# A change to a kernel

A Trainium2 kernel in raw Bass. Each change is traced through the code before it is run; then its result is given, and at the end why.

## The inputs

From the reference program:

~~~python
kernel_name = 'mk_adaln_ffn_d2_seqx_r4_fa6ca3'
~~~

The reference program's inputs, by name, type and shape:

~~~text
x: float32 [4, 512, 512]
cond_2048: float32 [4, 512]
L0_cond_W_ih: float32 [512, 1536]
L0_cond_W_hh: float32 [512, 1536]
L0_cond_b_ih: float32 [1536]
L0_cond_b_hh: float32 [1536]
L0_ffn_weight: float32 [512, 512]
L0_ffn_lora_A: float32 [8, 16, 512]
L0_ffn_lora_B: float32 [8, 512, 16]
L0_ffn_router_w: float32 [8, 512]
L1_ffn_gate_w: float32 [8, 512]
L1_ffn_gate_b: float32 [8]
L1_ffn_w1: float32 [8, 1024, 512]
L1_ffn_b1: float32 [8, 1024]
L1_ffn_w2: float32 [8, 512, 512]
L1_ffn_b2: float32 [8, 512]
~~~

## The kernel

This version passes the check below. Parts that the changes do not touch are left out, as marked.

~~~python
import numpy as np
import concourse.bass as bass
from concourse import mybir
from contextlib import ExitStack
F32 = mybir.dt.float32
F16 = mybir.dt.float16
I32 = mybir.dt.int32
U32 = mybir.dt.uint32
AX = mybir.AxisListType.X
ACT = mybir.ActivationFunctionType
ALU = mybir.AluOpType
B, T, D = 4, 512, 512
P = 128
K = D // P
TB = 64
NB = T // TB
N = B * TB
G3 = 3 * K
E = 8
RANK = 16
HALF = (K * 2 * D + K * D) // 2
UPW = K * 2 * D
WIDTH = 1024
PER = 5
CUTS = tuple(HALF * i // PER for i in range(PER + 1))
GIB = G3 * N
LORA_SCALE = 32.0 / RANK
GROUP = 3
AS, WS = 16.0, 64.0
PS = AS * WS
FT = P
FB = T // FT
# ... lines 33 to 42 stand in the diff
HELD_AT = (NT - HELD) * P
def ring(f):
    return LAST_RING if f == FB - 1 else 2
def loads(f, j):
    if f < FB - 1:
        return f * (ODD if j % 2 else EVEN) + j // 2 + 1
    return (FB - 1) * (EVEN, ODD, 0, 0)[j % LAST_RING] + j // LAST_RING + 1
VISITS = (0, 0, 7, 6, 5, 1, 4, 3, 2)
NV = len(VISITS)
WINDOW = {1: (0, 8), 2: (8, 14), 3: (22, 14), 4: (36, 14), 5: (50, 14), 6: (64, 21), 7: (85, 21), 8: (106, 21)}
PARTS = ((0, 0), (1, 0), (0, 1))
UP = [(half, k, w, a) for half in range(2) for k in range(K) for w, a in PARTS + ((None, None),) * (k == K - 1)]
DOWN = [(k, w, a) for k in range(K) for w, a in PARTS]
UP_HALF = DOWN + [(None, None, None)]
LOW = [(k, w, a) for k in range(K) for w, a in PARTS]
GI = [(k, w, a) for k in range(K) for w, a in PARTS]
BASE = [(o, k, w, a) for o in range(K) for k in range(K) for w, a in PARTS]
SAMPLE = [(b, k, w, a) for k in range(K) for b in (0, 1) for w, a in PARTS] + \
         [(b, k, w, a) for b in (2, 3) for k in range(K) for w, a in PARTS]
BASE_CUT = {2: (0, 8), 3: (8, 16), 4: (16, 24), 5: (24, 26), 6: (26, 34), 7: (34, 38), 8: (38, 43), 9: (43, 48)}
SAMPLE_CUT = {12: (0, 6), 13: (6, 12), 14: (12, 18), 16: (18, 25), 17: (25, 30), 18: (30, 36), 19: (36, 42),
# ... lines 64 to 79 stand in the diff
EARLY_BASE = [(o, k, w, a) for o in (0, 1, 3, 2) for k in range(K) for w, a in PARTS]
EARLY_CUT = {0: (0, 3), 2: (3, 12), 3: (12, 21), 4: (21, 30), 5: (30, 34), 6: (34, 39), 7: (39, 44), 8: (44, 48)}
RW = P + E
RANKS = 96
GRID_CHAIN = 2 + K
GRID_START = (4, 26, 50, 82)
GRID_DVE = {s + at: (b, j) for b, s in enumerate(GRID_START) for j, at in enumerate((0, 1, 4, 8, 12, 16))}
GRID_ABS = {s + 2 + 4 * k: (b, k) for b, s in enumerate(GRID_START) for k in range(K)}
GRID_HAT = {s + 3 + 4 * k: (b, k) for b, s in enumerate(GRID_START) for k in range(K)}
X_LO = [s + q for s in (13, 31, 40, 56, 67, 91) for q in range(2)]
L0_AT = (10, 24, 44, 65)
L0_LO = {10: (0, 0), 11: (0, 1), 24: (1, 0), 25: (1, 1), 44: (2, 0), 45: (2, 1), 65: (3, None)}
TURN_AT = {s: (b, j) for b, at in enumerate(((67, 68, 69, 70), (74, 75, 78, 79), (86, 87, 90, 91), (101, 102, 104, 105)))
           for j, s in enumerate(at)}
GW_AT = {s + k: (b, k) for b, s in enumerate((71, 80, 92, 106)) for k in range(K)}
GW_HI, B1_AT, B2_AT, TRI_AT = 110, 109, 106, 113
OTHER = {0, 1, GW_HI + 1, B2_AT + 1, TRI_AT, *GRID_DVE, *X_LO, *L0_LO}
MOE_AT = [s for s in range(FT) if s not in OTHER][:2 * E * PER]
MOE_HI = {s - 1: c for c, s in enumerate(MOE_AT)}
MOE_LO = {s: c for c, s in enumerate(MOE_AT)}
assert len(MOE_AT) == 2 * E * PER
MOE_STORE = {MOE_AT[n * PER + PER - 1]: n for n in range(2 * E)}
MOE_LOAD = {s + (2 if n in (6, 10, 11, 12, 13) else 3): n + 2 for s, n in MOE_STORE.items() if n + 2 < 2 * E}
X_LOAD = {2: 2, 16: 3, 35: 4, 42: 5, 59: 6, 69: 7}
L0_LOAD = {3: 0, 17: 1, 38: 2, 57: 3}
GRID_LOAD = {7: 1, 39: 2, 66: 3}
GI_STORE = {19: (2, 0), 26: (2, 1), 32: (3, 0), 40: (3, 1), 45: (4, 0), 51: (4, 1), 78: (6, 0), 86: (6, 1), 96: (7, 0),
# ... lines 107 to 128 left out
def adaln_ffn_kernel(nc, x, h0, grid, w_ih, w_hh, b_ih, b_hh, w_base, lora_a, lora_b, w_router,
# ... lines 130 to 136 left out
    with ctx:
# ... lines 138 to 152 left out
        hxs = sb("hxs", [P, 2, 2, K, B, FT], F16)
        xr = sb("xr", [P, K, B, FT], F32)
        x1 = sb("x1", [P, K, B, FT], F32)
        x1s = sb("x1s", [P, 2, K, B, FT], F16)
# ... lines 157 to 269 left out
        got = [[[unit(i).bitcast(F32) for i in GOT_UNITS[b]] for b in range(B)] for _ in range(FB - 1)] + \
# ... lines 271 to 275 left out
        back = [[bank[0], bank[1], bank[2], bank_l[1]]] * 2 + [[bank_l[0], bank_l[1], bank_l[0], bank_l[1]]]
# ... lines 277 to 300 left out
        names = """
            const_in bias_in gate_bias_in h0_in bias_row_in b2_in mix_zero l0_in x_in grid_in block_in row_stored zeroed rows_zero
            setup_dve zero_set const_set warm wih_hi whh_hi b2_hi b1_mm b1_hi l0_hi wih_split whh_split b1_split b2_split l0_split moe_lo moe_hi
            bias_zero bi_sum bi_ready bias_hi bias_row h_hi h_new h_ready gates_mm now_in rz_pre n_pre rz_done n_done gru_chain h_kept
# ... lines 305 to 312 left out
        S = {n: sem(n) for n in names}
# ... lines 314 to 342 left out
        def _(sp):
# ... lines 344 to 393 left out
            for s in range(FT):
                if s in PUT:
                    sp.wait_ge(S["h_ready"], s + 1)
# ... lines 397 to 458 left out
            def load_rows(f, j):
                if f or j > 1:
                    sp.wait_ge(S["xt_mm"], f * NT + max(j - 1, 0))
                sp.dma_start(xg[j % 2], x_rows[j * P:(j + 1) * P]).then_inc(rows_in[j % 2], 16)
# ... lines 463 to 471 left out
                    sp.wait_ge(S["out_stored"], 32 * (f - 1))
                if q == 0 and f == 0:
                    sp.wait_ge(S["l0_split"], 4)
                    sp.wait_ge(S["x_split"], NB)
                sp.dma_start(sums[f][:, :, :, q * TB:(q + 1) * TB], x[2 * f + q].rearrange("p k (b t) -> p k b t", b=B)
                             ).then_inc(S["block_in"], 16)
            def store_out(f, q):
                sp.wait_ge(S["final_done"], (f + 1) * B)
                sp.dma_start(out[2 * f + q].rearrange("p k (b t) -> p k b t", b=B), sums[f][:, :, :, q * TB:(q + 1) * TB]
                             ).then_inc(S["out_stored"], 16)
            def store_last(f):
                for k in range(K):
                    sp.wait_ge(S["half_done"], (6, 6, 7, 8)[k])
                    for q in range(2):
                        sp.dma_start(out[2 * f + q, :, k].rearrange("p (b t) -> p b t", b=B),
                                     sums[f][:, k, :, q * TB:(q + 1) * TB]).then_inc(S["out_stored"], 16)
            def load_head(f, s):
                g = f + 1
                if s < 2:
                    load_block(f, s)
                if 4 <= s < 16:
                    j, n = (s - 4) // 6, (s - 4) % 6
                    if n < K:
                        load_up(f, j, n)
                    else:
                        load_down(f, j, n - K)
                if 16 <= s < 19:
# ... lines 499 to 507 stand in the diff
                if j == 0 and u < 2 and f:
                    store_out(f - 1, u)
                if j == NT - 2 and u >= 4 and g == FB - 1:
                    load_block(g, u - 4)
                if u == 0 and 1 <= j < NT - 1:
                    load_up(f, j + 1, K - 1)
                if u == 0 and j in (7, 9, 11) and g + 1 < FB:
                    gi_load(2 * g + 2, 0, (j - 7) // 2)
                if u in (1, 2) and j >= 2:
                    load_down(f, j, u - 1)
                if u == 1 and j >= 2:
                    store_y(f, j - 2)
                if u == 2 and j + 2 < NT:
                    load_rows(f, j + 2)
                if u >= 3 and j + 2 < NT:
                    load_up(f, j + 2, u - 3)
            for f in range(FB - 1):
                for s in range(20):
                    sp.wait_ge(S["h_ready"], (f + 1) * FT + s + 1)
# ... lines 527 to 533 stand in the diff
            f = FB - 1
            for b in range(B):
                sp.wait_ge(gathered[b], f * 32)
            for j in range(2):
                for n in range(K):
                    load_up(f, j, n)
                for n in range(2):
                    load_down(f, j, n)
            sp.wait_ge(S["h_ready"], FB * FT + 1)
            for j in range(2, LAST_RING):
                for n in range(K):
                    load_up(f, j, n)
                for n in range(2):
                    load_down(f, j, n)
                store_out(f - 1, j - 2)
            sp.wait_ge(S["scattered"], FB * B * 2 * 16)
            for j in range(NT):
                if 4 <= j + 2 < NT:
                    load_rows(f, j + 2)
                if j + LAST_RING < NT:
                    for n in range(K):
                        load_up(f, j + LAST_RING, n)
                if j and j + LAST_RING - 1 < NT and j + LAST_RING - 1 >= LAST_RING:
                    for n in range(2):
                        load_down(f, j + LAST_RING - 1, n)
                if 0 < j <= NT - HELD:
                    store_y(f, j - 1)
            store_last(f)
            sp.wait_ge(S["out_stored"], 16 * 2 * (FB - 1 + B))
        @block.tensor
        def _(pe):
            mm = nc.tensor.matmul
            def gru(t):
# ... lines 567 to 571 left out
                pe.wait_ge(S["h_ready"], t + 1)
# ... lines 573 to 614 left out
            def early_base(f, lo, hi):
                if lo == 0:
                    pe.wait_ge(S["none_set"], 1)
                    pe.wait_ge(S["h_kept"], f * FT + EARLY + 1)
# ... lines 619 to 626 left out
            def late_base(f):
                for o, k, w, a in BASE:
                    mm(columns(bank[o][:, :], slice(EARLY, FT)), wbase[:, w, k, o * P:(o + 1) * P],
# ... lines 630 to 661 left out
            def head(s, f):
                if s == 0:
                    pe.wait_ge(S["h_kept"], (f + 1) * FT + 1)
# ... lines 665 to 670 left out
                        pe.wait_ge(S["d_out"], f * NT + 1)
                        pe.wait_ge(S["xt_out"], f * NT)
                    else:
                        pe.wait_ge(S["gi_done"], NV * G3)
                if s == 5:
                    pe.wait_ge(S["axw_done"], f * 2 + 2)
                    for b in range(B):
                        i = nc.tensor.transpose(bank_l[0][:, b * P:(b + 1) * P], axw[:, b].rearrange("p e r -> p (e r)"),
                                                idt[:, :])
                    i.then_inc(S["axt_mm"], 1)
                if 7 <= s < 7 + K:
                    if s == 7:
                        pe.wait_ge(S["ax_lo"], f + 1)
                    lora(f, s - 7)
                if s in BASE_CUT:
                    base(f, *BASE_CUT[s])
                if s == 15:
                    for b in range(B):
                        gate(f, b)
                if s == 17:
                    sub_hi(f, 0)
                    sub_hi(f, 1)
                if s == 18:
                    rank(f)
                if s in (19, 21):
                    sub_hi(f, (s - 15) // 2)
                if s in SAMPLE_CUT:
# ... lines 698 to 711 stand in the diff
            def last_head(f):
                pe.wait_ge(S["h_kept"], (f + 1) * FT + 1)
                pe.wait_ge(S["final_done"], f * B - 1)
                low(f, 0)
                pe.wait_ge(S["final_done"], f * B)
                low(f, 1)
                late_base(f)
                for half in range(2):
                    pe.wait_ge(S["axw_done"], f * 2 + half + 1)
                    for b in (2 * half, 2 * half + 1):
                        i = nc.tensor.transpose(bank_l[half][:, b % 2 * P:(b % 2 + 1) * P],
                                                axw[:, b].rearrange("p e r -> p (e r)"), idt[:, :])
                    i.then_inc(S["axt_mm"], 1)
                pe.wait_ge(S["ax_lo"], f + 2)
                for o in range(K):
                    lora(f, o)
                sample(f, 0, 18)
                for b in range(B):
                    gate(f, b)
                sample(f, 18, 27)
                rank(f)
                sample(f, 27, 29)
                sub_hi(f, 0)
                sub_hi(f, 1)
                sample(f, 29, 40)
                sub_hi(f, 2)
                sample(f, 40, 48)
# ... lines 739 to 762 left out
            def turn_back(f, b, banks):
                pe.wait_ge(S["mix_out"], f + 1)
                pe.wait_ge(S["combined"], f * B + b + 1)
                for k in range(K):
                    r = nc.tensor.transpose(banks[b][:, k * P:(k + 1) * P], got[f][b][0][:, k * P:(k + 1) * P], idt[:, :])
                    if f < FB - 1:
                        r = mm(banks[b][:, k * P:(k + 1) * P], b2w[:, k * P:(k + 1) * P], mixt[:, b],
                               start=False, stop=True, skip_group_check=True)
                r.then_inc(S["back_mm"], 1)
            def last_end(f):
# ... lines 773 to 780 left out
                turn_back(f, 0, turned)
                turn_back(f, 1, turned)
                for k in range(1, K):
                    add_held(f, 0, k)
                turn_back(f, 2, turned)
                for k in range(2):
                    add_held(f, 1, k)
                turn_back(f, 3, turned)
# ... lines 789 to 801 left out
            def keep_busy(f, s):
                if s in IDLE_HEAD:
                    pe.wait_ge(S["slots_done"], f + 1)
                for _ in range((IDLE_HEAD if s in IDLE_HEAD else IDLE_TAIL).get(s, 0)):
                    mm(bank_l[1][:, :], id16[:, :], gm[:, 0, 0, 0], start=True, stop=True, skip_group_check=True)
# ... lines 807 to 854 left out
                    pe.wait_ge(S["final_done"], f * B)
                if u < 3:
                    up(f, h, par, u)
                if u == 2 and first and f == FB - 1:
                    turn_mix(f)
                if u == 3 and more:
                    turn_rows(f, *after(h, par))
                if u in DOWN_CUT and not first:
                    down(f, *before(h, par), u)
                if u == 5 and first:
                    up(f, *after(h, par), -1)
                    turn_y(f, h, par)
                if u == 5 and not first:
                    turn_y(f, h, par)
                    if more:
                        up(f, *after(h, par), -1)
                if u == 5 and f == FB - 1 and 2 * h + par in HELD_TURN:
                    turn_held(HELD_TURN.index(2 * h + par))
            def last_down(f, i):
                if i < 2:
                    down(f, NT // 2, 0, 3 + i)
                if i >= 5 and not late(f):
                    if i >= 7:
                        pe.wait_ge(S["final_done"], f * B + i - 6)
                    turn_back(f, i - 5, back[f])
            def blk(g, gru_on):
                f = g - 1
# ... lines 882 to 888 stand in the diff
                    head(s, f)
# ... lines 890 to 913 stand in the diff
            def turn_grid(b, j):
                pe.wait_ge(S["grid_chain"], (b + 1) * GRID_CHAIN)
                if b or j:
                    pe.wait_ge(S["gmt_out"], b * K + j)
                for a in range(2):
                    for k in range(K):
                        i = nc.tensor.transpose(half_l[0][:, a, k], gm[:, a, b, k, j * P:(j + 1) * P], id16[:, :])
                i.then_inc(S["gmt_mm"], 1)
            def gate_grid(b, k):
                pe.wait_ge(S["gmt_out"], (b + 1) * K)
                pe.wait_ge(S["l0_split"], 4)
                for n, (j, w, a) in enumerate(LOW):
                    i = mm(p_gw[:, b, k], gmt[j][:, a, k], wgs[:, w, j], start=(n == 0), stop=(n == len(LOW) - 1))
                i.then_inc(S["gw_mm"], 1)
            pe.wait_ge(S["x_split"], 1)
            for m in range(G3):
                for j in range(len(GI)):
                    if (m, j) == (0, 0):
                        pe.wait_ge(S["wih_split"], 1)
                    if (m, j) == (0, len(GI) // 2):
                        pe.wait_ge(S["wih_split"], 2)
                    if m and m % K == 0 and j == 0:
                        pe.wait_ge(S["wih_split"], m // K + 2)
                    gi_piece(0, m, j)
            pe.wait_ge(S["bias_zero"], 3)
            pe.wait_ge(S["whh_split"], 2)
            for s in range(FT):
# ... lines 941 to 962 left out
        def _(act):
# ... lines 964 to 1062 left out
                    act.wait_ge(S["b1_mm"], 1)
                    run(b1_rows[:, 0], bank_l[1][0:2 * K * E, 0:P], ACT.Copy, scale=WS).then_inc(S["b1_hi"], 1)
            def head(s, f):
                if s in (3, 17):
                    which = int(s == 17)
                    act.wait_ge(S["top_diff"], f * 2 + which + 1)
                    run(tprs[f % 2][:, which], tdf[:, :, :], ACT.Sigmoid, scale=1 / PS).then_inc(S["top_prob"], 1)
                if s == 5 and f == FB - 1:
                    for half in range(2):
                        act.wait_ge(S["axt_mm"], f + half + 1)
                        cols = slice(half * 2 * P, (half + 1) * 2 * P)
                        run(axs[:, 0, cols], bank_l[half][:, 0:2 * P], ACT.Copy, scale=LORA_SCALE / WS).then_inc(S["ax_hi"], 1)
                if s == 5 and f < FB - 1:
                    act.wait_ge(S["axt_mm"], f + 1)
                    run(axs[:, 0], bank_l[0][:, :], ACT.Copy, scale=LORA_SCALE / WS).then_inc(S["ax_hi"], 1)
                if 8 <= s < 8 + K:
                    act.wait_ge(S["x1_done"], f * K + s - 7)
                    run(x1s[:, 0, s - 8], sums[f][:, s - 8], ACT.Copy, scale=AS).then_inc(S["x1_hi"], 1)
                if s == 16:
                    x2_hi(f, 0)
                    x2_hi(f, 1)
                if s == 17:
                    x2_lo(f, 0)
                    x2_lo(f, 1)
                if s in (18, 20):
                    x2_hi(f, s // 2 - 7)
                if s in (19, 21):
# ... lines 1090 to 1096 stand in the diff
                        act.wait_ge(S["back_mm"], (f - 1) * B + 1)
                    rows_out(f, 0, 0)
            def mix_out(f):
                act.wait_ge(S["mix_mm"], f + 1)
                if f:
                    act.wait_ge(S["back_mm"], f * B)
                run(mixt[:, :, :], half_l[0][0:RANKS, 0], ACT.Copy, scale=AS if f == FB - 1 else 1.0).then_inc(S["mix_out"], 1)
            def y_held(f, i):
                act.wait_ge(S["down_mm"], f * NT + NT - HELD + i + 1)
                run(held_y[i][:, 0].rearrange("p b n -> p (b n)"), bank_down[:, :], ACT.Copy, scale=AS / PS
                    ).then_inc(S["held_hi"], 1)
            def held_out(i):
                act.wait_ge(S["held_mm"], i + 1)
                run(held_t[i], held_ps[i], ACT.Copy).then_inc(S["held_out"], 1)
            def last_end(f):
                def scaled(b):
                    act.wait_ge(gathered[b], (f + 1) * 32)
                    run(got[f][b][0], got[f][b][0], ACT.Copy, scale=kept_p[:, b, 0:1]).then_inc(S["scaled"], 1)
                scaled(0)
                scaled(1)
                scaled(2)
                y_held(f, 1)
                scaled(3)
            def x2_hi(f, b):
                act.wait_ge(S["sample_mm"], f * B + b + 1)
                run(x2s[b][:, 0], bank[b][:, :], ACT.Copy, scale=1 / WS).then_inc(S["x2_hi"], 1)
            def x2_lo(f, b):
# ... lines 1124 to 1151 left out
                    if f == FB - 1 and j == 0:
                        act.wait_ge(S["scattered"], FB * B * 2 * 16)
                        for n in (2, 3):
                            act.dma_start(xg[n % 2], x_rows[n * P:(n + 1) * P]).then_inc(rows_in[n % 2], 16)
                if u == 5:
                    if f == FB - 1 and j - 1 == NT - HELD:
                        y_held(f, 0)
                    elif not first:
                        down_out(f, *before(h, par))
                    act.wait_ge(S["yt_mm"], f * NT + j + 1)
                    run(yt, bank_yt, ACT.Copy).then_inc(S["yt_out"], 1)
                    if f == FB - 1 and j in HELD_TURN:
                        held_out(HELD_TURN.index(j))
            def end(f, i):
                if i == 1:
                    down_out(f, NT // 2, 0)
                if late(f) and i in SCALED_TAIL:
                    scaled(f, SCALED_TAIL[i])
                if not late(f) and 4 <= i < 4 + B:
                    scaled(f, i - 4)
            def scaled(f, b):
                act.wait_ge(gathered[b], (f + 1) * 32)
                run(got[f][b][0], got[f][b][0], ACT.Copy, scale=tprs[f % 2][:, 1, b, 0:1]).then_inc(S["scaled"], 1)
            def blk(g, gru_on):
                f = g - 1
                def step(s):
                    if gru_on:
# ... lines 1179 to 1204 stand in the diff
                    gates_now((g + 1) * FT, 0)
            act.wait_ge(S["warm"], 1)
            run(warm, warm, ACT.Sigmoid)
            def wih_hi(c):
                act.wait_ge(wih_in[c], 16)
                run(wih_part(wih[:, 0].rearrange("p k n -> p (k n)"), c), wih_part(wm32[0], c), ACT.Copy,
                    scale=WS).then_inc(S["wih_hi"], 1)
            def whh_hi(q):
                act.wait_ge(whh_in[q], 16)
                run(part_of(whh[:, 0].rearrange("p k n -> p (k n)"), q), part_of(wm32[1], q), ACT.Copy,
                    scale=WS).then_inc(S["whh_hi"], 1)
            x_hi(0)
            wih_hi(0)
            wih_hi(1)
            wih_hi(2)
            act.wait_ge(S["bi_ready"], 1)
            gi_out(0, 0)
            gi_out(0, 1)
            wih_hi(3)
            gi_out(0, 2)
            gi_out(0, 3)
            whh_hi(0)
            gi_out(0, 4)
            gi_out(0, 5)
            whh_hi(1)
            for m in range(6, 9):
                gi_out(0, m)
# ... lines 1232 to 1240 left out
            for s in range(FT):
                ends = s + 1 in (TB, FT)
                gru(s, None if ends else s + 1)
                prelude(s)
                if ends:
                    act.wait_ge(S["gi_done"], 6 * G3 if s + 1 == TB else NV * G3)
                    gates_now(s + 1, (s + 1) % FT)
# ... lines 1248 to 1251 left out
        def _(dve):
            V = nc.vector
            tt_, ts_, stt_ = V.tensor_tensor, V.tensor_scalar, V.scalar_tensor_tensor
            def gru(t):
# ... lines 1256 to 1280 left out
                tt_(hs_lo, hh[:, :, 1], early_hi, ALU.subtract).then_inc(S["h_ready"], 1)
# ... lines 1282 to 1324 left out
            def prelude(s):
# ... lines 1326 to 1332 left out
                if s == 0:
                    dve.wait_ge(S["bias_in"], 16 * 3)
                    step(ts_(b1s[:, :, 1], b1s[:, :, 1], 1.0, None, ALU.add))
                    step(ts_(bg[:, :], bg[:, :], PS, None, ALU.mult))
# ... lines 1337 to 1339 left out
                if s == TRI_AT:
                    dve.wait_ge(S["const_set"], 1)
                    step(V.tensor_tensor_scan(tri[:, :], ones[:, :], idt[:, :], 0.0, ALU.mult, ALU.add))
                    step(tt_(tri[:, :], tri[:, :], idt[:, :], ALU.subtract))
# ... lines 1344 to 1365 left out
                    dve.wait_ge(S["low_mm"], f * 2 + 2)
                    V.tensor_copy(lg[:, 0:2], p_low[0][:, :, P:])
                    link(V.tensor_copy(lg[:, 2:4], p_low[1][:, :, P:]))
                for b in range(B):
                    i = V.max(top[:, b], lg[:, b])
                link(i)
            def route_b():
                for b in range(B):
                    i = V.max_index(tix[:, b], top[:, b], lg[:, b])
                tt_(tdf[:, :, 0:1], top[:, :, 0:1], top[:, :, 1:2], ALU.subtract)
                tt_(tdf[:, :, 1:2], top[:, :, 1:2], top[:, :, 0:1], ALU.subtract).then_inc(S["top_diff"], 1)
                link(i)
                link(V.tensor_copy(tif[:, :, :], tix[:, :, 0:2]))
            def route_c():
                link(tt_(pick[:, :, :, :], iote[:, :].unsqueeze(1).unsqueeze(1).to_broadcast([P, B, 2, E]),
                         tif[:, :, :].unsqueeze(3).to_broadcast([P, B, 2, E]), ALU.is_equal))
            def x1_sum(f, o):
                if o == 0:
                    dve.wait_ge(S["block_in"], (f + 1) * 32)
                dve.wait_ge(S["l0_mm"], f * K + o + 1)
                stt_(sums[f][:, o].rearrange("p b t -> p (b t)"), bank[o][:, :], 1 / PS,
                     sums[f][:, o].rearrange("p b t -> p (b t)"), ALU.mult, ALU.add).then_inc(S["x1_done"], 1)
            def x1_low(f, o):
                dve.wait_ge(S["x1_hi"], f * K + o + 1)
                stt_(x1s[:, 1, o].rearrange("p b t -> p (b t)"), sums[f][:, o].rearrange("p b t -> p (b t)"), AS,
                     x1s[:, 0, o].rearrange("p b t -> p (b t)"), ALU.mult, ALU.subtract).then_inc(S["x1_lo"], 1)
            def head(s, f):
# ... lines 1393 to 1400 stand in the diff
                    route_b()
                if s == 3:
                    route_c()
                    dve.wait_ge(S["top_prob"], f * 2 + 1)
                    link(tt_(tw[:, :, :, :], pick[:, :, :, :], tprs[f % 2][:, 0].unsqueeze(3).to_broadcast([P, B, 2, E]), ALU.mult))
                    link(tt_(dense[:, :, :], tw[:, :, 0], tw[:, :, 1], ALU.add))
                if s == 4:
                    for q in range(2):
                        tt_(axw[:, 2 * q:2 * q + 2], p_low[q][:, :, 0:P].rearrange("p b (e r) -> p b e r", e=E),
                            dense[:, 2 * q:2 * q + 2].unsqueeze(3).to_broadcast([P, 2, E, RANK]), ALU.mult
                            ).then_inc(S["axw_done"], 1)
                if s == 6 and f == FB - 1:
                    for half in range(2):
                        dve.wait_ge(S["ax_hi"], f + half + 1)
                        cols = slice(half * 2 * P, (half + 1) * 2 * P)
                        stt_(axs[:, 1, cols], bank_l[half][:, 0:2 * P], LORA_SCALE / WS, axs[:, 0, cols], ALU.mult, ALU.subtract
                             ).then_inc(S["ax_lo"], 1)
                if s == 6 and f < FB - 1:
                    dve.wait_ge(S["ax_hi"], f + 1)
                    stt_(axs[:, 1], bank_l[0][:, :], LORA_SCALE / WS, axs[:, 0], ALU.mult, ALU.subtract
                         ).then_inc(S["ax_lo"], 1)
                if 7 <= s < 7 + K:
                    x1_sum(f, s - 7)
                low_at = 8 if f == FB - 1 else 11
                if low_at <= s < low_at + K:
                    x1_low(f, s - low_at)
                if s == 14 and f == FB - 1:
# ... lines 1428 to 1517 left out
            def last_end(f):
# ... lines 1519 to 1522 left out
                def add_back(b, n):
                    dve.wait_ge(S["back_mm"], f * B + b + 1)
                    if n:
                        dve.wait_ge(S["half_done"], n)
                    tt_(sums[f][:, :, b], turned[b][:, :].rearrange("p (k t) -> p k t", k=K), sums[f][:, :, b], ALU.add
                        ).then_inc(S["half_done"], 1)
# ... lines 1529 to 1535 left out
                combine(2)
                add_back(0, 0)
                y_held(1)
                add_back(1, 1)
                add_back(2, 2)
                combine(3)
                add_held(0, 3)
                add_held(1, 4)
                add_back(3, 5)
                add_held(2, 6)
                add_held(3, 7)
            def combine(f, b):
                dve.wait_ge(S["scaled"], f * B + b + 1)
                stt_(got[f][b][0], got[f][b][1], tprs[f % 2][:, 1, b, 1:2], got[f][b][0], ALU.mult, ALU.add
                     ).then_inc(S["combined"], 1)
            def add_back(f, b):
                dve.wait_ge(S["back_mm"], f * B + b + 1)
                tt_(sums[f][:, :, b], back[f][b][:, :].rearrange("p (k t) -> p k t", k=K), sums[f][:, :, b], ALU.add
                    ).then_inc(S["final_done"], 1)
            def end(f, i):
                if late(f) and i in COMBINE_TAIL:
                    combine(f, COMBINE_TAIL[i])
                if not late(f) and i >= 5:
                    add_back(f, i - 5)
                if not late(f) and 4 <= i < 4 + B:
                    combine(f, i - 4)
            def blk(g, gru_on):
                f = g - 1
# ... lines 1564 to 1589 stand in the diff
                n[0] += 1
                i.then_inc(S["setup_dve"], 1)
                dve.wait_ge(S["setup_dve"], n[0])
            def wih_lo(c):
                dve.wait_ge(S["wih_hi"], c + 1)
                stt_(wih_part(wih[:, 1].rearrange("p k n -> p (k n)"), c), wih_part(wm32[0], c), WS,
                     wih_part(wih[:, 0].rearrange("p k n -> p (k n)"), c), ALU.mult, ALU.subtract
                     ).then_inc(S["wih_split"], 1)
            def whh_lo(q):
                dve.wait_ge(S["whh_hi"], q + 1)
                stt_(part_of(whh[:, 1].rearrange("p k n -> p (k n)"), q), part_of(wm32[1], q), WS,
                     part_of(whh[:, 0].rearrange("p k n -> p (k n)"), q), ALU.mult, ALU.subtract
                     ).then_inc(S["whh_split"], 1)
            for clean in (rz, omz):
                step(V.memset(clean[:, :, :], 0.0))
            step(V.memset(hh[:, :, :], 0.0))
            for clean in (hs, hs_early):
                step(V.memset(clean[:, :, :], 0.0))
            step(V.memset(rz[:, 0:K * B, 1:GROUP - 1], 1.0))
            step(V.memset(ws_col[:, :], WS))
            x_lo(0, 0)
            x_lo(0, 1)
            for c in range(4):
                wih_lo(c)
            dve.wait_ge(S["h0_in"], 16)
            step(ts_(hh[:, :, 1:2], h_in.unsqueeze(2), AS, None, ALU.mult))
            step(V.tensor_copy(early_hi, hh[:, :, 1]))
            V.tensor_copy(hs_hi, early_hi).then_inc(S["h_hi"], 1)
            tt_(hs_lo, hh[:, :, 1], early_hi, ALU.subtract).then_inc(S["h_ready"], 1)
# ... lines 1619 to 1623 left out
            for s in range(FT):
# ... lines 1625 to 1630 left out
        def _(pool):
            Q = nc.gpsimd
            def keep(t, par, col):
                pool.wait_ge(S["h_ready"], t + 2)
                Q.tensor_copy(hxs[:, par, :, :, :, col].rearrange("p s k b -> p s (k b)"), hs_new
                              ).then_inc(S["h_kept"], 1)
            def scatter(f, n):
                b, c = n // 2, n % 2
                if n == 0:
                    pool.wait_ge(S["slots_done"], f + 1)
                    pool.wait_ge(S["xt_mm"], f * NT) if f else pool.wait_ge(S["zeroed"], 16 * NT)
                if c == 0:
                    pool.wait_ge(S["x2_lo"], f * B + b + 1)
                Q.indirect_dma_start(x_rows, bass.IndirectOffsetOnAxis(ap=slot_u[:, b, c:c + 1], axis=0),
                                     unit(7 + b), None).then_inc(S["scattered"], 16)
            def gather(f, n):
                b, c = n // 2, n % 2
                at = slot_u if f < FB - 1 else slot_c
                if n == 0:
                    for par in range(2):
                        pool.wait_ge(y_stored[par], 16 * (uses(f, ODD if par else EVEN, par) + int(f < FB - 1)))
                    pool.wait_ge(S["sample_mm"], (f + 1) * B)
                    if f == FB - 1:
                        pool.wait_ge(S["held_prob"], 1)
                        pool.wait_ge(S["out_stored"], f * 32)
                Q.indirect_dma_start(got[f][b][c], None, y_rows,
                                     bass.IndirectOffsetOnAxis(ap=at[:, b, c:c + 1], axis=0)
                                     ).then_inc(gathered[b], 16)
            def blk(g, gru_on):
                f = g - 1
                if gru_on:
                    if f:
                        pool.wait_ge(S["l0_mm"], f * 4)
# ... lines 1664 to 1681 stand in the diff
            Q.memset(warm, 0.0).then_inc(S["warm"], 1)
            Q.memset(bias_n[:, :], 0.0).then_inc(S["bias_zero"], 1)
            Q.memset(bias_to[:, :], 0.0).then_inc(S["bias_zero"], 1)
            pool.wait_ge(S["bias_zero"], 2)
            Q.memset(bias_to[:, 4:8 * B:8], AS).then_inc(S["bias_zero"], 1)
            pool.wait_ge(S["gate_bias_in"], 16 * 2)
            Q.tensor_tensor(bi[:, 0:2 * K], bi[:, 0:2 * K], bh[:, 0:2 * K], ALU.add).then_inc(S["bi_sum"], 1)
            pool.wait_ge(S["bi_sum"], 1)
            Q.tensor_scalar(bi[:, :], bi[:, :], PS, None, ALU.mult).then_inc(S["bi_ready"], 1)
            for n in ("h_kept", "d_out"):
                Q.sem_inc(S[n], 1)
            for s in y_stored:
                Q.sem_inc(s, 16)
            Q.memset(zeros, 0.0).then_inc(S["zero_set"], 1)
            Q.memset(b2w[:, :], 0.0)
            Q.memset(mix[:, :, :], 0.0).then_inc(S["mix_zero"], 1)
            Q.memset(none[:, :], 0.0).then_inc(S["none_set"], 1)
            for const, value in ((ones, 1.0), (ones_as, AS)):
                Q.memset(const[:, :], value)
            pool.wait_ge(S["const_in"], 16 * 3)
            Q.tensor_copy(iott[:, 0:E], iote[:, :])
            Q.tensor_scalar(iott[:, E:], iote[:, :], float(E), None, ALU.add)
            Q.tensor_scalar(full[:, :], iote[:, 0:K], float(P), float(P), ALU.mult, ALU.add)
            Q.tensor_scalar(own_at[:, :], iote[:, :], float(P), None, ALU.mult)
            Q.tensor_scalar(over_at[:, :], iote[:, :], -float(P), float(P * (E - 1)), ALU.mult, ALU.add
                            ).then_inc(S["const_set"], 1)
            for s in range(FT):
                keep(s, 0, s)
                if s == FT - 8:
# ... lines 1711 to 1761 left out
~~~

## The check

Each version is built for the chip and then run in the instruction-level simulator with its race detector on. The run must end, and the outputs must be finite and agree with the reference within bounds. A version can fail by a data race, a semaphore race, a deadlock, NaN or inf, wrong values, a read of memory that it has not written, or a refusal by the build. The simulator fills memory that was never written with NaN and refuses most reads of bytes that still belong to an earlier tile.

## Change 1, to the kernel above

~~~diff
--- before.py
+++ after.py
@@ -33,10 +33,10 @@
 FN = B * FT
 NT = (2 * FN + E * (P - 1)) // P
 SLOT = 6
-HEAD = 29
-TAIL = 9
+HEADS = (31, 31, 29, 29)
+TAILS = tuple(FT - n - NT * SLOT for n in HEADS)
 EVEN, ODD = (NT + 1) // 2, NT // 2
-assert NT == 15 and HEAD + NT * SLOT + TAIL == FT
+assert NT == 15 and TAILS == (7, 7, 9, 9)
 PICKED, LAST_RING = 2, 4
 HELD = 2
 HELD_TURN = (8, 10)
@@ -64,16 +64,16 @@
               20: (42, 48)}
 UP_CUT = {-1: (0, 5), 0: (5, 12), 1: (12, 19), 2: (19, 26)}
 DOWN_CUT = {3: (0, 5), 4: (5, 12)}
-SCATTER = {19: (0,), 20: (1,), 21: (2, 3), 22: (4,), 23: (5, 6), 24: (7,)}
-GATHER_EACH = {FT - TAIL + 2 + n: (n,) for n in range(2 * B - 1)}
-GATHER_PAIRS = {FT - TAIL + 2 + b: (2 * b, 2 * b + 1) for b in range(B)}
-GATHER_LATE = 2
-IDLE_HEAD = {26: 5, 27: 4}
-IDLE_TAIL = {FT - TAIL + 2: 5, **{FT - TAIL + i: 4 for i in range(5, TAIL)}}
-GOT_UNITS = ((2, 7), (5, 8), (6, 9), (11, 1))
-SCALED_TAIL, COMBINE_TAIL = {5: 0, 7: 1}, {6: 0, 8: 1}
-SCALED_HEAD, COMBINE_HEAD = {1: 2, 6: 3}, {5: 2, 20: 3}
-BACK_HEAD = {25 + b: b for b in range(B)}
+SCATTER_EACH = {19 + n: (n,) for n in range(2 * B)}
+SCATTER_PAIRS = {19: (0,), 20: (1,), 21: (2, 3), 22: (4,), 23: (5, 6), 24: (7,)}
+GATHER_EACH = {FT - 5 + n: (n,) for n in range(5)}
+GATHER_PAIRS = {FT - 7 + b: (2 * b, 2 * b + 1) for b in range(B)}
+GATHER_LATE = {0: 5, 2: 6, 4: 7}
+IDLE_HEAD = {28: 5}
+IDLE_TAIL = {FT - 5: 5, FT - 2: 4, FT - 1: 4}
+GOT_UNITS = ((2, 7), (5, 8), (6, 0), (11, 1))
+SCALED_TAIL, COMBINE_TAIL = {5: 0}, {6: 0}
+SCALED_HEAD, COMBINE_HEAD = {0: 1, 6: 2, 12: 3}, {5: 1, 20: 2, 24: 3}
 def late(f):
     return f < FB - 2
 EARLY = 96
@@ -499,9 +499,9 @@
                     gi_load(2 * g + 1, 1, s - 16)
                 if s == 19:
                     sp.wait_ge(S["scattered"], (f + 1) * B * 2 * 16)
-                    load_rows(f, 0)
                     if f:
                         sp.wait_ge(S["combined"], f * B)
+                    load_rows(f, 0)
                     load_rows(f, 1)
             def load_slot(f, j, u):
                 g = f + 1
@@ -527,7 +527,7 @@
                     load_head(f, s)
                 for j in range(NT):
                     for u in range(SLOT):
-                        sp.wait_ge(S["h_ready"], (f + 1) * FT + HEAD + j * SLOT + u + 1)
+                        sp.wait_ge(S["h_ready"], (f + 1) * FT + HEADS[f] + j * SLOT + u + 1)
                         load_slot(f, j, u)
                 store_y(f, NT - 2)
                 store_y(f, NT - 1)
@@ -698,14 +698,14 @@
                     sample(f, *SAMPLE_CUT[s])
                 if s == 24:
                     turn_mix(f)
-                if f and s in BACK_HEAD:
-                    if BACK_HEAD[s] == 0:
+                if f and s >= HEADS[f] - B:
+                    if s - HEADS[f] + B == 0:
                         pe.wait_ge(S["x2_lo"], (f + 1) * B)
                         pe.wait_ge(S["slots_done"], f + 1)
-                    turn_back(f - 1, BACK_HEAD[s], back[f - 1])
-                if s == HEAD - 2:
+                    turn_back(f - 1, s - HEADS[f] + B, back[f - 1])
+                if s == HEADS[f] - 2:
                     turn_rows(f, 0, 0)
-                if s == HEAD - 1:
+                if s == HEADS[f] - 1:
                     if f:
                         pe.wait_ge(S["final_done"], (f - 1) * B + 1)
                     up(f, 0, 0, -1)
@@ -882,7 +882,7 @@
                 def step(s):
                     if gru_on:
                         gru(g * FT + s)
-                for s in range(HEAD if gru_on else 0):
+                for s in range(HEADS[f] if gru_on else 0):
                     step(s)
                     if s in IDLE_HEAD and f == 0:
                         keep_busy(f, s)
@@ -890,24 +890,24 @@
                 if not gru_on:
                     last_head(f)
                 for u in range(SLOT):
-                    step(HEAD + u)
+                    step(HEADS[f] + u)
                     slot(f, 0, 0, u, first=True)
                 for it in range(ODD - 1):
                     for par in (1, 0):
                         for u in range(SLOT):
-                            step(it * 2 * SLOT + (HEAD + SLOT + (1 - par) * SLOT + u))
+                            step(it * 2 * SLOT + (HEADS[f] + SLOT + (1 - par) * SLOT + u))
                             slot(f, it + (1 - par), par, u)
                 for j in (NT - 2, NT - 1):
                     for u in range(SLOT):
-                        step(HEAD + j * SLOT + u)
+                        step(HEADS[f] + j * SLOT + u)
                         slot(f, j // 2, j % 2, u, more=j + 1 < NT)
                 if not gru_on:
                     last_end(f)
                     return
-                for i in range(TAIL):
-                    step(HEAD + NT * SLOT + i)
+                for i in range(TAILS[f]):
+                    step(HEADS[f] + NT * SLOT + i)
                     if g < FB - 1:
-                        keep_busy(f, HEAD + NT * SLOT + i)
+                        keep_busy(f, HEADS[f] + NT * SLOT + i)
                     elif i in EARLY_CUT:
                         early_base(g, *EARLY_CUT[i])
                     last_down(f, i)
@@ -1090,7 +1090,7 @@
                     x2_lo(f, (s - 15) // 2)
                 if f and s in SCALED_HEAD and late(f - 1):
                     scaled(f - 1, SCALED_HEAD[s])
-                if s == HEAD - 2:
+                if s == HEADS[f] - 2:
                     if f:
                         act.wait_ge(S["up_mm"], 2 * f * NT)
                     if f and late(f - 1):
@@ -1179,26 +1179,26 @@
                         if s + 1 == TB:
                             act.wait_ge(gi_in[1], 48 * g)
                         gru(g * FT + s, s + 1 if s + 1 < FT else None)
-                for s in range(HEAD):
+                for s in range(HEADS[f]):
                     step(s)
                     head(s, f)
                 for u in range(SLOT):
-                    step(HEAD + u)
+                    step(HEADS[f] + u)
                     slot(f, 0, 0, u, first=True)
                 for it in range(ODD - 1):
                     for par in (1, 0):
                         for u in range(SLOT):
-                            step(it * 2 * SLOT + (HEAD + SLOT + (1 - par) * SLOT + u))
+                            step(it * 2 * SLOT + (HEADS[f] + SLOT + (1 - par) * SLOT + u))
                             slot(f, it + (1 - par), par, u)
                 for j in (NT - 2, NT - 1):
                     for u in range(SLOT):
-                        step(HEAD + j * SLOT + u)
+                        step(HEADS[f] + j * SLOT + u)
                         slot(f, j // 2, j % 2, u, more=j + 1 < NT)
                 if not gru_on:
                     last_end(f)
                     return
-                for i in range(TAIL):
-                    step(HEAD + NT * SLOT + i)
+                for i in range(TAILS[f]):
+                    step(HEADS[f] + NT * SLOT + i)
                     end(f, i)
                 if gru_on and g + 1 < FB:
                     act.wait_ge(gi_in[0], 48 * g)
@@ -1393,8 +1393,8 @@
                 if f and late(f - 1):
                     if s in COMBINE_HEAD:
                         combine(f - 1, COMBINE_HEAD[s])
-                    if s in BACK_HEAD:
-                        add_back(f - 1, BACK_HEAD[s])
+                    if s >= HEADS[f] - B:
+                        add_back(f - 1, s - HEADS[f] + B)
                 if s in (1, 15):
                     route_a(int(s == 15), f)
                 if s in (2, 16):
@@ -1564,26 +1564,26 @@
                 def step(s):
                     if gru_on:
                         gru(g * FT + s)
-                for s in range(HEAD):
+                for s in range(HEADS[f]):
                     step(s)
                     head(s, f)
                 for u in range(SLOT):
-                    step(HEAD + u)
+                    step(HEADS[f] + u)
                     slot(f, 0, 0, u)
                 for it in range(ODD - 1):
                     for par in (1, 0):
                         for u in range(SLOT):
-                            step(it * 2 * SLOT + (HEAD + SLOT + (1 - par) * SLOT + u))
+                            step(it * 2 * SLOT + (HEADS[f] + SLOT + (1 - par) * SLOT + u))
                             slot(f, it + (1 - par), par, u)
                 for j in (NT - 2, NT - 1):
                     for u in range(SLOT):
-                        step(HEAD + j * SLOT + u)
+                        step(HEADS[f] + j * SLOT + u)
                         slot(f, j // 2, j % 2, u)
                 if not gru_on:
                     last_end(f)
                     return
-                for i in range(TAIL):
-                    step(HEAD + NT * SLOT + i)
+                for i in range(TAILS[f]):
+                    step(HEADS[f] + NT * SLOT + i)
                     end(f, i)
             n = [0]
             def step(i):
@@ -1664,18 +1664,19 @@
                     else:
                         pool.wait_ge(S["gi_mm"], NV * G3)
                 gathers = GATHER_EACH if late(f) else GATHER_PAIRS
+                scatters = SCATTER_EACH if late(f) else SCATTER_PAIRS
                 for s in range(FT):
                     if gru_on:
                         keep(s + g * FT, g % 2, s)
-                    if s == min(SCATTER) - 1 and f == FB - 2:
+                    if s == 18 and f == FB - 2:
                         pool.wait_ge(S["l0_mm"], (f + 1) * K)
                         Q.memset(spare_rows[:, 0:4 * D], 0.0).then_inc(S["rows_zero"], 1)
-                    after_gru = gru_on and f > 0 and s == GATHER_LATE
-                    if gru_on and (s in SCATTER or s in gathers or after_gru):
+                    after_gru = gru_on and f > 0 and s in GATHER_LATE
+                    if gru_on and (s in scatters or s in gathers or after_gru):
                         pool.wait_ge(S["gates_mm"], 2 * (g * FT + s + 2))
                     if after_gru:
-                        gather(f - 1, 2 * B - 1)
-                    for n in SCATTER.get(s, ()):
+                        gather(f - 1, GATHER_LATE[s])
+                    for n in scatters.get(s, ()):
                         scatter(f, n)
                     for n in gathers.get(s, ()):
                         gather(f, n)
~~~

### Trace

1. The diff, hunk by hunk.
   - Constants: `HEAD`/`TAIL` become `HEADS = (31, 31, 29, 29)` and `TAILS`.
   - Tables: scatter, gather, idle, scaled and combine tables move. `GOT_UNITS[2]` goes from (6, 9) to (6, 0), and `BACK_HEAD` goes.
   - SP: the `combined` wait moves ahead of `load_rows(f, 0)`, and slot waits on `h_ready` use `HEADS[f]`.
   - PE: `turn_back` runs at `HEADS[f]-B` onwards, `turn_rows` at `HEADS[f]-2`, `up` at `HEADS[f]-1`, with loops resized.
   - ACT: `rows_out` position and loops.
   - DVE: `add_back` position and loops.
   - Pool: two scatter tables, and three late gathers (5, 6, 7) at steps 0, 2, 4.

2. Counts. FT=128, NT=(1024+1016)//128=15, slots take 90 steps. TAILS = 128-31-90=7, 7, then 9, 9; the assert holds. `late(f)` is f<2, so exactly the 31-step heads own late gathers. In `blk`, f=g-1 runs 0..3, so every `HEADS[f]` index is legal. Step numbers for f=0: head 0..30, first slot 31..36. The paired loop starts at it=0, par=1: 31+6+0=37; the last slot j=14 starts at 31+84=115 and ends at 120; the tail is 121..127. All 128 GRU steps are issued once, on PE, ACT and DVE alike.

3. Are all eight gathers issued once for each f? For f=0 and 1: `GATHER_EACH` gives 123:0, 124:1, 125:2, 126:3, 127:4. The next block (f=1 or 2, `gru_on`) issues 5, 6, 7 at s=0, 2, 4 as `gather(f - 1, ...)`. For f=2, `GATHER_PAIRS` gives 121..124, two each, and block f=3 has `gru_on` false, so `after_gru` is false. Each `gathered[b]` therefore rises by 32 per f, which `(f + 1) * 32` expects. Scatters: 19..26 for f<2, the six-step table otherwise; eight each time, 128 on `scattered`.

4. Do the late gathers deadlock? Gather 5 at s=0 waits `gates_mm` for 2*(g*128+2), which PE meets at its step 1. ACT head 0 runs `scaled(f-1, 1)`, needing gathers 2 and 3, issued by Pool at 125 and 126. Their gates are GRU matmuls up to steps 126 and 127 of the former block, all before ACT's stop. ACT head 6 needs gathers 4 and 5: PE step 0 and step 1, reached. ACT head 12 needs 6 and 7: PE steps 3 and 5, reached. No cycle.

5. The scaled/combine order. Semaphore `scaled` counts in order b=0 (tail 5), 1 (head 0), 2 (head 6), 3 (head 12). DVE combines 0 at tail 6, 1 at head 5, 2 at 20, 3 at 24, again in order, with `combined` reaching 4(f) at head 24. PE `turn_back(f-1, b)` sits at 27..30 for f=1 and 25..28 for f=2, after every combine in program order. Semaphore order is monotone.

6. SP at s=19 now blocks until DVE head 24. Does DVE need anything SP issues after that? SP has already issued both blocks (s<2), ring weights (s 4..15) and gi loads (16..18). What follows is row loads, first used by PE `turn_rows` at 29 (f=1) or 27 (f=2), after 24. For f=0 and 1, SP also needs scatter 7 at s=26, whose gate is PE's step 27, earlier than `turn_rows` at 29. For f=2 the last scatter is at 24, gated by PE step 25, before 27. That closes without a cycle.

7. Who else owns unit 0? The layout of `unit` is left out; the moved wait fits `xg[0]` being unit 0, as the old wait before `load_rows(f, 1)` fits unit 1 in `GOT_UNITS[3]`. On that reading gather 5 writes it after gather 0 waited for all y stores, and these follow every transpose of xg. `combine(f-1, 2)` reads it at head 20, and `load_rows(f, 0)` now follows `combined >= f*B`. `turn_back` reads only `got[..][0]`, unit 6, not unit 0. Unit 9 leaves the table: with combine 2 at head 20 it would meet the scatter source `unit(7 + 2)`. Any other tenant of unit 0 early in a head is in left-out lines.

8. For f=2 the pair gather also writes unit 0 (at 123). `combine` is at tail 4+b, so b=2 at tail 6. Rows of f=3 can be fetched only once their scatters land, and these wait on `x2_lo` of f=3. That work follows DVE's f=2 tail in the dependency chain as far as printed; no load of rows 0 and 1 for f=3 is printed.

9. Units 7 and 8 as scatter sources: combine 0 ends in the former tail, combine 1 at DVE head 5, while `x2_hi`, `x2_lo` and the row writes come from head 16 on. Clear. `tprs[(f-1)%2]` is read at head 24 while head 17 writes `tprs[f%2][:, 1]`: different buffers.

10. `slot_u` is read by gather 7 at s=4 and rewritten by routing after head 15. ACT head 12 waits `gathered[3]`, and later DVE GRU steps depend on ACT's gates, so the overwrite follows the landing. Ordered.

11. PSUM. `back[0]` and `back[1]` hold bank 0..2 and `bank_l[1]`. The wait on `x2_lo >= (f+1)*B` still precedes the first `turn_back`, and the offsets to `turn_rows` and `up` are unchanged (b=2 with `turn_rows`, b=3 with `up`). `keep_busy` writes `bank_l[1]` at head 28 for f=0 only, after `slots_done`, and in tails at 123, 126, 127; the old positions relative to tail start were 2 and 5..8, so these are a subset. For g=3 the tail keeps 9 steps, and `EARLY_CUT` keys 0, 2..8 all run.

12. Could `mix_out(f)` stall ACT on `back_mm >= f*B`, now reached at PE head 30? The printed ACT head ends with `rows_out` and never calls `mix_out`, so it runs in a slot, at step 31 or later. `rows_out` at 29 waits on `back_mm` only for `>= (f-1)*B+1`, met at PE 27. No hang.

13. SP slot gates shift by two: `gi_load(2g+2)` at j=7 falls at step 73, past the 64 steps of the half it replaces. `store_out(f-1)` waits `final_done` 4f, which `add_back` reaches at DVE head 30. Printed uses of removed names are all replaced.

14. The riskiest new access is gather 5 and combine 2 on unit 0 against row loading; the moved `S["combined"]` wait closes it. What stays open is an unprinted user of unit 0. The forecast is a pass.

Verdict before the run: it passes the check (chance of passing: 80 in 100).

### Result

The version passed the check. It also gave the right result on a Trainium2 chip.

## Why change 1 passed

A near version deadlocked:

~~~text
DeadlockException: Deadlock detected!
simulate(): machine quiescent with 58 timeline(s) still parked — deadlock:
  core 0 I-2332: parked on SemWait { wait: SyncWait { sync_type: semaphore, id: 201, ant_name: Some("final_done"), wait_mode: sem_ge_imm, wait_value: Some(8), wait_reg: None }, receive_overhead_ns: 0 }
  core 0 I-37689: parked on SemWait { wait: SyncWait { sync_type: semaphore, id: 201, ant_name: Some("final_done"), wait_mode: sem_ge_imm, wait_value: Some(8), wait_reg: None }, receive_overhead_ns: 29 }
~~~

From that version to this one:

~~~diff
--- before.py
+++ after.py
@@ -75,5 +75,4 @@
 SCALED_TAIL, COMBINE_TAIL = {5: 0}, {6: 0}
 SCALED_HEAD, COMBINE_HEAD = {0: 1, 6: 2, 12: 3}, {5: 1, 20: 2, 24: 3}
-BACK_HEAD = {27 + b: b for b in range(B)}
 def late(f):
     return f < FB - 2
@@ -700,9 +699,9 @@
                 if s == 24:
                     turn_mix(f)
-                if f and s in BACK_HEAD:
-                    if BACK_HEAD[s] == 0:
+                if f and s >= HEADS[f] - B:
+                    if s - HEADS[f] + B == 0:
                         pe.wait_ge(S["x2_lo"], (f + 1) * B)
                         pe.wait_ge(S["slots_done"], f + 1)
-                    turn_back(f - 1, BACK_HEAD[s], back[f - 1])
+                    turn_back(f - 1, s - HEADS[f] + B, back[f - 1])
                 if s == HEADS[f] - 2:
                     turn_rows(f, 0, 0)
@@ -1395,6 +1394,6 @@
                     if s in COMBINE_HEAD:
                         combine(f - 1, COMBINE_HEAD[s])
-                    if s in BACK_HEAD:
-                        add_back(f - 1, BACK_HEAD[s])
+                    if s >= HEADS[f] - B:
+                        add_back(f - 1, s - HEADS[f] + B)
                 if s in (1, 15):
                     route_a(int(s == 15), f)
~~~

`HEADS = (31, 31, 29, 29)` makes head length depend on `f`, so the place that could most easily break is the four late write-backs, which must all fit inside the head of f=1 and the head of f=2. The test `s >= HEADS[f] - B` with index `s - HEADS[f] + B` gives b = 0..3 at steps 27..30 for f=1 and 25..28 for f=2, on PE and DVE alike. `COMBINE_HEAD` ends at 24, before both.

The near version used `BACK_HEAD = {27 + b: b for b in range(B)}`. For f=2 the head stops at 28, so only b=0 and b=1 were issued. `final_done` had 4 from f=1's block and gained 2, ending at 6. The message shows two instructions parked on `final_done` at 8. These are likely SP's `store_out(1, 0)`, which waits for `(f + 1) * B` = 8, and PE's slot wait `f * B` = 8 at f=2; the message names neither engine. The deciding rule comes from the code: a table keyed by step loses entries beyond the loop that walks it. The message confirms the semaphore and value.

The unit 0 reuse is separate. The moved `S["combined"]` wait puts the last combine before `load_rows(f, 0)`; no run here tests it without that wait.

The trace in hindsight. Step 5 decides it by placing `turn_back` at 25..28 for f=2, though it counts PE only and the final step ranks unit 0 higher.

Step 13 is false for f=2: "which `add_back` reaches at DVE head 30". There the head ends at 28, and `final_done` reaches 8 at head 28. Step 12 has the same slip: "now reached at PE head 30" and "at step 31 or later" hold for f=1; for f=2 they are 28 and 29. Its "`rows_out` at 29" and "met at PE 27" also hold for f=1 only; for f=2 they are 27 and 25, so the order it argues from is kept.

Steps 7, 8 and 10 rest on left-out lines: the layout of `unit`, how tiles 0 and 1 of f=3 get their rows, and the writer of `slot_u`. The pass settles their doubts for the checked run, and the correct chip result agrees without proving every ordering.

To carry over. When a loop length becomes dependent on the block, check every step-keyed table against each block's range, and count the increments issued against the waits that expect them, including the shortest block.
